# A change to a kernel

A Trainium2 kernel in raw Bass. Each change is traced through the code before it is run; then its result is given, and at the end why.

## The inputs

From the reference program:

~~~python
kernel_name = 'mk_sandwich_d1_jaxref_r8_60c4e7'
~~~

The reference program's inputs, by name, type and shape:

~~~text
L0_attn_x: float32 [2, 1024, 128]
L0_attn_Wq: float32 [128, 1024]
L0_attn_Wk: float32 [128, 1024]
L0_attn_Wv: float32 [128, 1024]
L0_attn_Wo: float32 [1024, 128]
L0_attn_bo: float32 [128]
L0_attn_rel_pos_bias: float32 [16, 128]
L0_ffn_Wfc_s: float32 [128, 512]
L0_ffn_bfc_s: float32 [512]
L0_ffn_Wproj_s: float32 [512, 128]
L0_ffn_bproj_s: float32 [128]
L0_ffn_Wr: float32 [128, 8]
L0_ffn_Wfc: float32 [8, 128, 512]
L0_ffn_bfc: float32 [8, 512]
L0_ffn_Wproj: float32 [8, 512, 128]
L0_ffn_bproj: float32 [8, 128]
~~~

## The kernel

This version passes the check below. Parts that the changes do not touch are left out, as marked.

~~~python
from contextlib import ExitStack
import concourse.bass as bass
from concourse import mybir
def transformer_block(
    nc: bass.Bass,
    x: bass.AP,
    Wqk: bass.AP,
    Wv: bass.AP,
    Wo2: bass.AP,
    bo: bass.AP,
    rel_steps: bass.AP,
    layer_bias: bass.AP,
    Wfc_s: bass.AP,
    Wproj_s: bass.AP,
    Wr: bass.AP,
    W_halves: bass.AP,
    W_bias: bass.AP,
    out: bass.AP,
):
    f32 = mybir.dt.float32
    f32r = mybir.dt.float32r
    i32 = mybir.dt.int32
    u32 = mybir.dt.uint32
    ALU = mybir.AluOpType
    ACT = mybir.ActivationFunctionType
    AX = mybir.AxisListType.X
    P = 128
    B, T, D = x.shape
    H = rel_steps.shape[1]
    HD = Wv.shape[1]
    DH = HD // H
    NB = B * T // P
    QB = T // P
    HI_BY_ACT = 3
    S = B * QB
    CH = 4
    W = CH * P
    NC = QB // CH
    E = Wr.shape[1]
    NE = E + 1
    HID = Wfc_s.shape[1]
    HB = HID // P
    NCH = NB // CH
    HALVES = 2 * E
    TS = 2 * P
    NJ = TS // P
    NT = (2 * B * T + E * (TS - 1)) // TS
    ROW = D + 2
    HI_OF_TILE = 2
    NW = 6
    NO = 4
    RE = B * T
    EA, EB = 7, 2
    ROWS = H * P * (EA + EB)
    assert ROWS >= (E - 1) * RE + (NT - RE // TS) * TS
    EPS = 1e-5
    MASKED = 1e30
    SCALE = -1.0 / DH
    NORMS = ([(0, CH * c) for c in range(NCH)] + [(n, QB * b) for b in range(B) for n in (1, 2)]
             + [(3, CH * c) for c in range(NCH)])
    norms_to = lambda n, lo: NORMS.index((n, lo)) + 1
    assert (P, D, DH, B, NC) == (128, 128, 64, 2, 2)
    LAG_PE = 2
    LAG_ACT = 2
    LAG_DVE = 2
    GROUPS = [1 if i < CH else 2 for i in range(QB)]
    G_UNIT = sum(GROUPS)
    G_HEAD = B * G_UNIT
    def group_of(s, g):
        return (s // QB) * G_UNIT + sum(GROUPS[: s % QB]) + g
    PV_SLOT = {}
    WO_SLOT = {}
    PV0 = [7, 8, 9, 9]
    PV1 = [11, 11, 11, 12, 13, 13, 14, 14]
    WO = [11, 15]
    QK = [0, 1]
    for _b in range(B):
        for _c, _pv in enumerate((PV0, PV1)):
            for _s in sorted(set(_pv)):
                PV_SLOT[QB * _b + _s] = (_b, _c, _pv.index(_s), len(_pv) - _pv[::-1].index(_s))
            WO_SLOT[QB * _b + WO[_c]] = (_b, _c)
    QK_SLOT = {QK[0]: (0, 1, 0), QK[1]: (0, 1, 1), QB + QK[0]: (1, 0, 0), QB + QK[1]: (1, 0, 1)}
    TAIL = max(WO_SLOT) + 1
    SHARED_USE = sorted([(s, "qk", n, b, half) for s, (n, b, half) in QK_SLOT.items()]
                        + [(s % S, "wo", -(s // S), b, c) for s, (b, c) in WO_SLOT.items()])
    assert len({u[0] for u in SHARED_USE}) == len(SHARED_USE)
    v_dram = nc.dram_tensor("v_scratch", (B * T, HD), f32, kind="Internal").ap()
    split_dram = nc.dram_tensor("split_scratch", (HALVES, P, 2 * HID), f32, kind="Internal").ap()
    rows_dram = nc.dram_tensor("rows_scratch", (ROWS, ROW), f32, kind="Internal").ap()
    y_dram = nc.dram_tensor("y_scratch", (2 * B * T + ROWS, D), f32, kind="Internal").ap()
    ctx = ExitStack()
    with ctx:
        def sb(name, shape, dt=f32):
            return ctx.enter_context(nc.sbuf_tensor(name, shape, dt))
        def pb(name, shape):
            return ctx.enter_context(nc.psum_tensor(name, shape, f32))
        def sem(name):
            return ctx.enter_context(nc.semaphore(name))
        x_sb = sb("x_sb", [P, NB, D])
        normed_rows = sb("normed_rows", [P, NB, ROW])
        normed = normed_rows[:, :, 0:D]
        acc = sb("acc", [P, NB, D])
        nT_hi = sb("nT_hi", [P, B * T], f32r)
        nT_lo = sb("nT_lo", [P, B * T], f32r)
        wqk = sb("wqk", [P, H, 2 * DH])
        wqk_hl = sb("wqk_hl", [P, 4 * DH], f32r)
        wqk_hi, wqk_lo = wqk_hl[:, 0:2 * DH], wqk_hl[:, 2 * DH:4 * DH]
        wv = sb("wv", [P, HD])
        wo = sb("wo", [P, H, D])
        far = sb("far", [P, H])
        bias_all = sb("bias_all", [P, H, 2 * P])
        bias_b = [sb(f"bias_{b}", [P, T]) for b in range(B)]
        q_hl = [sb(f"q_hl{b}", [P, T], f32r) for b in range(B)]
        k_hl = [sb(f"k_hl{b}", [P, 2, T], f32r) for b in range(B)]
        v_raw = [sb(f"v_raw{b}", [P, QB, DH]) for b in range(B)]
        v_hl = [sb(f"v_hl{b}", [P, QB, 2 * DH], f32r) for b in range(B)]
        probs = [sb(f"probs{r}", [P, T]) for r in range(4)]
        pT_hi = [sb(f"pT_hi{c}", [P, CH * (c + 1), W], f32r) for c in range(NC)]
        pT_lo = [sb(f"pT_lo{c}", [P, CH * (c + 1), W], f32r) for c in range(NC)]
        oT = [sb(f"oT{c}", [P, W]) for c in range(NC)]
        head_out = [sb(f"head_out{c}", [P, W]) for c in range(NC)]
        row_min = sb("row_min", [P, S])
        row_sum = sb("row_sum", [P, S])
        row_inv = sb("row_inv", [P, S])
        ident = sb("ident", [P, P])
        bo_all = sb("bo_all", [P, D])
        stats = sb("stats", [P, NB, 6])
        mv = sb("mv", [P, NB, 2])
        var_eps = sb("var_eps", [P, NB])
        warm = sb("warm", [P, 1])
        minus_half = sb("minus_half", [P, NB])
        newton = sb("newton", [P, NB])
        rstd = sb("rstd", [P, NB])
        wv_hi = pT_hi[1][:, 0:2, :].rearrange("p a b -> p (a b)")
        wv_lo = pT_lo[1][:, 0:2, :].rearrange("p a b -> p (a b)")
        wfc_raw = v_raw[0][:].rearrange("p a b -> p (a b)")
        wfc_hi, wfc_lo = pT_hi[0][:, 0, :], pT_hi[0][:, 1, :]
        wproj_raw = bias_b[0][:, 0:HB * D].rearrange("p (k d) -> p k d", d=D)
        wproj_hi = pT_hi[0][:, 2, :].rearrange("p (k d) -> p k d", d=D)
        wproj_lo = pT_hi[0][:, 3, :].rearrange("p (k d) -> p k d", d=D)
        flat = lambda a: a.rearrange("p a b -> p (a b)")
        acc_rows = lambda a, c: flat(a[:])[:, c * W:(c + 1) * W]
        half_raw = flat(normed_rows[:])[:, 0:HID]
        half_hl = flat(normed_rows[:])[:, HID:3 * HID].bitcast(f32r)
        rows = [normed_rows[:], flat(bias_all[:])[:, 0:NB * ROW].rearrange("p (t r) -> p t r", r=ROW)]
        halves = lambda a: [a[:, 0:2 * HID], a[:, 2 * HID:4 * HID]]
        tile_w = [halves(flat(k_hl[0][:])), halves(flat(k_hl[1][:])), [q_hl[0][:], q_hl[1][:]],
# ... lines 148 to 194 left out
        logit = sb("logit", [P, NB, E])
        rank = sb("rank", [P, NB, E])
        pick = [sb(f"pick{i}", [P, NB, E]) for i in range(2)]
        order = sb("order", [P, E])
        top = [sb(f"top{i}", [P, NB]) for i in range(2)]
        first = sb("first", [P, NB])
        acc_T = acc[:].rearrange("p t d -> p (t d)")
        offset = sb("offset", [P, NB])
        shift = sb("shift", [P, NB])
        score_ps = pb("score_ps", [P, 2 * T])
        trans_ps = [pb(f"trans_ps{r}", [P, W]) for r in range(2)]
        out_ps = pb("out_ps", [P, W])
        shared_ps = pb("shared_ps", [P, W])
        banks = [score_ps[:, r * W:(r + 1) * W] for r in range(4)]
        turned = [out_ps, shared_ps]
        def scores_at(i):
            return P if i == CH else 0
        def scores_of(i):
            return score_ps[:, i * W:(i + 1) * W] if i < CH else score_ps[:, (i % 2) * T + scores_at(i):(i % 2 + 1) * T]
        def scores_before(i):
            banks_of = lambda j: {j} if j < CH else {2 * (j % 2), 2 * (j % 2) + 1}
            return max(j for j in range(i - QB, i) if banks_of(j % QB) & banks_of(i)) + 1
        act_passed = sem("act_passed")
        dve_passed = sem("dve_passed")
        pool_passed = sem("pool_passed")
        x_loaded = [sem(f"x_loaded{c}") for c in range(NCH)]
        wqk_loaded = sem("wqk_loaded")
        wv_loaded = sem("wv_loaded")
        wo_loaded = sem("wo_loaded")
        bo_loaded = sem("bo_loaded")
        acc_started = sem("acc_started")
        small_loaded = sem("small_loaded")
        bias_loaded = [sem(f"bias_loaded{i}") for i in range(2)]
        var_ready = sem("var_ready")
        root_ready = sem("root_ready")
        ident_ready = sem("ident_ready")
        pool_done = sem("pool_done")
        dve_done = sem("dve_done")
        wqk_scaled = sem("wqk_scaled")
        wv_hi_done = sem("wv_hi_done")
        wv_split = sem("wv_split")
        normed_ready = sem("normed_ready")
        moe_in_ready = sem("moe_in_ready")
        offset_ready = sem("offset_ready")
        out_normed = sem("out_normed")
        nT_psum = sem("nT_psum")
        nT_hi_ready = sem("nT_hi_ready")
        nT_ready = sem("nT_ready")
        v_psum = sem("v_psum")
        v_evac_act = sem("v_evac_act")
        v_evac_dve = sem("v_evac_dve")
        v_stored = [sem(f"v_stored{r}") for r in range(4)]
        late_stored = sem("late_stored")
        zeros_ready = sem("zeros_ready")
        wqk_hi_done = sem("wqk_hi_done")
        wqk_ready = sem("wqk_ready")
        bias_ready = sem("bias_ready")
        v_loaded = [sem(f"v_loaded{b}") for b in range(B)]
        v_hi_done = sem("v_hi_done")
        v_ready = sem("v_ready")
        qk_psum = sem("qk_psum")
        qk_hi = sem("qk_hi")
        qk_lo = sem("qk_lo")
        q_copied = [sem(f"q_copied{b}") for b in range(B)]
        acc_added = sem("acc_added")
        k_copied = [sem(f"k_copied{b}") for b in range(B)]
        scores_ready = sem("scores_ready")
        far_zeroed = sem("far_zeroed")
        min_ready = sem("min_ready")
        probs_ready = sem("probs_ready")
        pT_psum = sem("pT_psum")
        pT_hi_ready = sem("pT_hi_ready")
        pT_ready = sem("pT_ready")
        inv_ready = sem("inv_ready")
        oT_psum = sem("oT_psum")
        far_used = sem("far_used")
        oT_ready = sem("oT_ready")
        wo_psum = sem("wo_psum")
        wo_scaled = sem("wo_scaled")
        moe_w_loaded = sem("moe_w_loaded")
        half_loaded = sem("half_loaded")
        half_hi_done = sem("half_hi_done")
        half_ready = sem("half_ready")
        half_stored = sem("half_stored")
        rows_emptied = sem("rows_emptied")
        empty_moved = sem("empty_moved")
        tables_ready = sem("tables_ready")
        picks_ready = sem("picks_ready")
        rank_psum = sem("rank_psum")
        before_ready = sem("before_ready")
        table_ready = sem("table_ready")
        fields_ready = sem("fields_ready")
        slots_ready = sem("slots_ready")
        rows_named = sem("rows_named")
        rows_copied = sem("rows_copied")
        dispatched = sem("dispatched")
        shared_turned = sem("shared_turned")
        shared_ready = sem("shared_ready")
        tile_w_loaded = [sem(f"tile_w_loaded{i}") for i in range(NW)]
        tile_bias_loaded = [sem(f"tile_bias_loaded{i}") for i in range(NW)]
        tile_rows_loaded = [sem(f"tile_rows_loaded{i}") for i in range(NW)]
        xT_psum = sem("xT_psum")
        xT_hi_ready = sem("xT_hi_ready")
        xT_ready = sem("xT_ready")
        tile_fc_psum = sem("tile_fc_psum")
        tile_hidden = sem("tile_hidden")
        tile_hi_act = sem("tile_hi_act")
        tile_hi_dve = sem("tile_hi_dve")
        tile_lo = sem("tile_lo")
        tile_psum = sem("tile_psum")
        yT_ready = sem("yT_ready")
        y_psum = sem("y_psum")
        y_ready = sem("y_ready")
        y_stored = [sem(f"y_stored{i}") for i in range(NO)]
        y_loaded = [sem(f"y_loaded{c}") for c in range(NCH)]
        y_summed = sem("y_summed")
        wfc_hi_done = sem("wfc_hi_done")
        wfc_ready = sem("wfc_ready")
        wr_ready = sem("wr_ready")
        logit_psum = sem("logit_psum")
        exp_ready = sem("exp_ready")
        logit_ready = sem("logit_ready")
        fc_psum = sem("fc_psum")
        wproj_hi_done = sem("wproj_hi_done")
        wproj_ready = sem("wproj_ready")
        hidden_ready = sem("hidden_ready")
        hidden_hi_act = sem("hidden_hi_act")
        hidden_hi_dve = sem("hidden_hi_dve")
        hidden_lo_ready = sem("hidden_lo_ready")
        moe_psum = sem("moe_psum")
        gated_ready = sem("gated_ready")
        result_ready = sem("result_ready")
        result_stored = sem("result_stored")
        block = ctx.enter_context(nc.Block())
        x_blocks = x.rearrange("b (t p) d -> p (b t) d", p=P)
        out_blocks = out.rearrange("b (t p) d -> p (b t) d", p=P)
        @block.sync
        def _(sp):
            def load_x(c):
                sp.dma_start(x_sb[:, CH * c:CH * (c + 1), :],
                             x_blocks[:, CH * c:CH * (c + 1), :]).then_inc(x_loaded[c], 16)
            load_x(0)
            load_x(1)
            sp.dma_start(wqk[:], Wqk).then_inc(wqk_loaded, 16)
            load_x(2)
            load_x(3)
            sp.dma_start(bias_all[:, 0:1, :], rel_steps[:, 0:1, :]).then_inc(bias_loaded[0], 16)
            sp.dma_start(bias_all[:, 1:H, :], rel_steps[:, 1:H, :]).then_inc(bias_loaded[1], 16)
            sp.dma_start(wo[:], Wo2).then_inc(wo_loaded, 16)
            sp.dma_start(wr[:], Wr).then_inc(small_loaded, 16)
            sp.dma_start(layer_bias_T[:], layer_bias).then_inc(small_loaded, 16)
            def store_v(t):
                sp.wait_ge(v_evac_act, t + 1)
                sp.wait_ge(v_evac_dve, t + 1)
                if t in v_late:
                    for half in range(2):
                        sp.dma_start(v_dram[t * P:(t + 1) * P, half * W:(half + 1) * W], v_half(t, half)).then_inc(late_stored, 16)
                else:
                    sp.dma_start(v_dram[t * P:(t + 1) * P, :], probs[t % 4][:]).then_inc(v_stored[t % 4], 16)
            def load_v(h, b):
                src = bass.AP(v_dram.tensor, h * DH + b * T * HD, [[HD, P], [P * HD, QB], [1, DH]])
                sp.dma_start(v_raw[b][:], src).then_inc(v_loaded[b], 16)
            def place_q(h, b):
                sp.wait_ge(qk_lo, h * (2 * B) + 2 * b + 2)
                for part in range(2):
                    sp.dma_start(q_hl[b][part * DH:(part + 1) * DH, :].bitcast(f32),
                                 k_hl[b][0:DH, part, :].bitcast(f32)).then_inc(q_copied[b], 16)
            def place_k(h, b):
                sp.wait_ge(q_copied[b], h * 32 + 32)
                sp.dma_start(k_hl[b][0:DH, :, :].bitcast(f32), k_hl[b][DH:P, :, :].bitcast(f32))\
                  .then_inc(k_copied[b], 16)
            def load_half(h):
                sp.dma_start(half_raw, bass.AP(W_halves.tensor, h * (P * HID), [[HID, P], [1, HID]])).then_inc(half_loaded, 16)
            def store_half(h):
                sp.wait_ge(half_ready, h + 1)
                sp.dma_start(bass.AP(split_dram.tensor, h * (P * 2 * HID), [[2 * HID, P], [1, 2 * HID]]),
                             half_hl.bitcast(f32)).then_inc(half_stored, 16)
            def store_empty(h):
                sp.wait_ge(empty_moved, h + 1)
                for rows_of, lo, n in ((empty_a, 0, EA), (empty_b, H * P * EA, EB)):
                    sp.dma_start(bass.AP(rows_dram.tensor, lo * ROW + h * (P * n * ROW), [[n * ROW, P], [1, n * ROW]]),
                                 rows_of.rearrange("p j r -> p (j r)")).then_inc(rows_emptied, 16)
            def head(h, last=False):
                if not (isinstance(h, int) and h == 0):
                    sp.wait_ge(v_ready, h * B)
                load_v(h, 1)
                place_q(h, 1)
                place_k(h, 1)
                if not last:
                    sp.wait_ge(v_ready, h * B + 1)
                    load_v(h + 1, 0)
                    place_q(h + 1, 0)
                    place_k(h + 1, 0)
                store_half(h)
                store_empty(h)
                if not last:
                    load_half(h + 1)
            for t in range(NB):
                store_v(t)
                if t == 5:
                    place_q(0, 0)
                if t == 7:
                    place_k(0, 0)
                if t == late - 1:
                    for r in range(4):
                        sp.wait_ge(v_stored[r], 16 * (QB // 4))
                    load_v(0, 0)
            for r in range(4):
                sp.wait_ge(v_stored[r], 16 * (late // 4))
            sp.wait_ge(late_stored, 16 * 2 * len(v_late))
            sp.wait_ge(nT_ready, NCH)
            load_half(0)
            head(0)
            with sp.Fori(1, H - 1) as h:
                head(h)
            head(H - 1, last=True)
            sp.wait_ge(v_ready, (H - 1) * B + 1)
            sp.wait_ge(min_ready, (H - 1) * S + QB)
            sp.dma_start(wfc_raw, Wfc_s).then_inc(moe_w_loaded, 16)
            sp.dma_start(wproj_raw, Wproj_s.rearrange("(k p) n -> p k n", p=P)).then_inc(moe_w_loaded, 16)
            def load_weights(i):
                e = sp.value_load(tile_expert_i[0:1, i:i + 1], min_val=0, max_val=E - 1)
                if i >= NW:
                    sp.wait_ge(yT_ready, i - NW + 1)
                elif i == NW - 2:
                    sp.wait_ge(fc_psum, NCH * HB)
                for part in range(2):
                    sp.dma_start(tile_w[i % NW][part].bitcast(f32),
                                 bass.AP(split_dram.tensor, e * (2 * P * 2 * HID) + part * (P * 2 * HID),
                                         [[2 * HID, P], [1, 2 * HID]])).then_inc(tile_w_loaded[i % NW], 16)
                sp.dma_start(tile_bias[:, i, :], bass.AP(W_bias.tensor, e * (P * 8), [[8, P], [1, 8]]))\
                  .then_inc(tile_bias_loaded[i % NW], 16)
            def load_rows(i):
                first_row = sp.value_load(tile_base_i[0:1, i:i + 1], min_val=0, max_val=ROWS - TS)
                if i >= NW:
                    sp.wait_ge(xT_psum, i - NW + 1)
                sp.dma_start(tile_rows[i], bass.AP(rows_dram.tensor, first_row * ROW, [[ROW, P], [P * ROW, NJ], [1, ROW]]))\
                  .then_inc(tile_rows_loaded[i % NW], 16)
            sp.wait_ge(half_stored, 16 * HALVES)
            sp.wait_ge(scores_ready, H * S)
            sp.wait_ge(oT_psum, H * B * NC)
            sp.wait_ge(table_ready, 1)
            for i in range(NW - 2):
                load_weights(i)
            sp.wait_ge(dispatched, 16 * 2 * NB)
            for i in range(NW - 2):
                load_rows(i)
            for i in range(NW - 2, NT):
                load_weights(i)
                load_rows(i)
            for i in range(NT - NO, NT):
                sp.wait_ge(y_stored[i % NO], 16 * NJ * (i // NO + 1))
            for c in range(NCH):
                for k in range(2):
                    lo = k * B * T + c * W
                    sp.dma_start(y_part[k][:, CH * c:CH * (c + 1), :],
                                 y_dram[lo:lo + W, :].rearrange("(t p) d -> p t d", p=P)).then_inc(y_loaded[c], 16)
            for c in range(NCH):
                sp.wait_ge(result_ready, c + 1)
                sp.dma_start(out_blocks[:, CH * c:CH * (c + 1), :],
                             normed[:, CH * c:CH * (c + 1), :]).then_inc(result_stored, 16)
            sp.wait_ge(result_stored, 16 * NCH)
        @block.gpsimd
        def _(pool):
            own = [0]
            def then_wait(ins):
                own[0] += 1
                ins.then_inc(pool_done, 1)
                pool.wait_ge(pool_done, own[0])
            then_wait(pool.memset(ident[:], 0.0))
            pool.affine_select(out=ident[:], in_=ident[:], compare_op=ALU.not_equal, fill=1.0, base=0,
                               pattern=[[-1, P]], channel_multiplier=1).then_inc(ident_ready, 1)
            def make_tables():
                then_wait(pool.iota(token[:], pattern=[[P, NB]], base=0, channel_multiplier=1))
                then_wait(pool.iota(count_i[:], pattern=[[1, NT]], base=0, channel_multiplier=0))
                then_wait(pool.tensor_copy(count[:], count_i[:]))
                then_wait(pool.tensor_scalar(ones[:], ident[:], 0.0, 1.0, ALU.mult, ALU.add))
                then_wait(pool.tensor_scalar(taken[:, NB * E:(NB + 1) * E], ident[:, 0:E], 0.0, None, ALU.mult))
                then_wait(pool.tensor_copy(before_me[:], ones[:]))
                then_wait(pool.affine_select(out=before_me[:], in_=before_me[:], compare_op=ALU.is_gt, fill=0.0, base=0,
                                             pattern=[[1, P]], channel_multiplier=-1))
                pool.sem_inc(tables_ready, 1)
            def make_empty():
                pool.wait_ge(wv_split, 1)
                for rows_of, lo, n in ((empty_a, 0, EA), (empty_b, H * P * EA, EB)):
                    then_wait(pool.memset(rows_of, 0.0))
                    then_wait(pool.iota(empty_dest[:, 0:n], pattern=[[1, n]], base=2 * B * T + lo, channel_multiplier=n))
                    then_wait(pool.tensor_copy(rows_of[:, :, D + 1].bitcast(i32), empty_dest[:, 0:n]))
            def move_empty(h):
                if isinstance(h, int) and h == 0:
                    pool.sem_inc(empty_moved, 1)
                    return
                pool.wait_ge(rows_emptied, h * 32)
                pool.sem_inc(pool_passed, 1)
                for rows_of, n in ((empty_a, EA), (empty_b, EB)):
                    dest = rows_of[:, :, D + 1].bitcast(i32)
                    last = pool.tensor_scalar(dest, dest, P * n, None, ALU.add)
                last.then_inc(empty_moved, 1)
            def split_half(h):
                pool.wait_ge(half_loaded, h * 16 + 16)
                if not (isinstance(h, int) and h == 0):
                    pool.sem_inc(pool_passed, 1)
                    pool.wait_ge(half_stored, h * 16)
                pool.sem_inc(pool_passed, 1)
                pool.tensor_copy(half_hl[:, 0:HID], half_raw).then_inc(half_hi_done, 1)
                pool.wait_ge(half_hi_done, h + 1)
                pool.sem_inc(pool_passed, 1)
                pool.tensor_tensor(half_hl[:, HID:2 * HID], half_raw, half_hl[:, 0:HID], ALU.subtract).then_inc(half_ready, 1)
            def root(n, lo, hi):
                pool.wait_ge(var_ready, norms_to(n, lo))
                pool.tensor_tensor(rstd[:, lo:hi], var_eps[:, lo:hi], minus_half[:, lo:hi], ALU.pow).then_inc(root_ready, 1)
            def split_wqk(h):
                pool.sem_inc(pool_passed, 1)
                pool.tensor_copy(wqk_hi, wqk[:, h, :]).then_inc(wqk_hi_done, 1)
                pool.wait_ge(wqk_hi_done, h + 1)
                pool.sem_inc(pool_passed, 1)
                pool.tensor_tensor(wqk_lo, wqk[:, h, :], wqk_hi, ALU.subtract).then_inc(wqk_ready, 1)
            def shape_bias(h):
                then_wait(pool.tensor_scalar(bias_all[:, h, :], bias_all[:, h, :], far[:, h:h + 1], SCALE,
                                             ALU.subtract, ALU.mult))
                near = bias_all[:, h, P:2 * P]
                then_wait(pool.affine_select(out=near, in_=near, compare_op=ALU.is_ge, fill=MASKED, base=0,
                                             pattern=[[-1, P]], channel_multiplier=1))
            def take_bias(h, b):
                pool.sem_inc(pool_passed, 1)
                pool.tensor_copy(bias_b[b][:, T - 2 * P:T], bias_all[:, h, :]).then_inc(bias_ready, 1)
            def zero_pads():
                for c in range(NC):
                    for part in (pT_hi, pT_lo):
                        zero = part[c][:, CH * c + CH - 1, (CH - 2) * P:(CH - 1) * P]
                        pool.tensor_scalar(zero, ident[:], 0.0, None, ALU.mult).then_inc(zeros_ready, 1)
            def split_v(h, b):
                n = h * B + b
                pool.wait_ge(v_loaded[b], h * 16 + 16)
                pool.sem_inc(pool_passed, 1)
                pool.tensor_copy(v_hl[b][:, :, 0:DH], v_raw[b][:]).then_inc(v_hi_done, 1)
                pool.wait_ge(v_hi_done, n + 1)
                pool.tensor_tensor(v_hl[b][:, :, DH:2 * DH], v_raw[b][:], v_hl[b][:, :, 0:DH],
                                   ALU.subtract).then_inc(v_ready, 1)
            def add_head(h, b, c):
                n = h * (B * NC) + b * NC + c
                pool.wait_ge(wo_scaled, n + 1)
                if isinstance(n, int) and n == 0:
                    pool.wait_ge(acc_started, B)
                else:
                    pool.wait_ge(acc_added, n)
                blocks = slice(QB * b + CH * c, QB * b + CH * (c + 1))
                pool.tensor_tensor(acc[:, blocks, :], acc[:, blocks, :],
                                   head_out[c][:].rearrange("p (t d) -> p t d", d=D), ALU.add)\
                    .then_inc(acc_added, 1)
            def slot(h, s, carried, last):
                if carried and s + S in WO_SLOT:
                    add_head(h - 1, *WO_SLOT[s + S])
                if s in WO_SLOT:
                    add_head(h, *WO_SLOT[s])
                if s == 1:
                    if carried:
                        pool.wait_ge(min_ready, h * S)
                    take_bias(h, 1)
                if s == 5:
                    pool.wait_ge(qk_psum, h * (2 * B) + 2 * B)
                    if not last:
                        split_wqk(h + 1)
                    if carried:
                        pool.wait_ge(oT_psum, h * (B * NC))
                    split_v(h, 1)
                if s == 0 and not carried:
                    pool.wait_ge(bias_loaded[1], 16)
                    then_wait(pool.tensor_copy(far[:, 1:H], bias_all[:, 1:H, 0]))
                elif not carried:
                    shape_bias(s)
                if s in (QB, QB + 1) and not carried:
                    b = s - QB
                    pool.wait_ge(bo_loaded, 16)
                    pool.wait_ge(late_stored, 16 * 2 * len(v_late))
                    pool.tensor_copy(acc[:, QB * b:QB * (b + 1), :],
                                     bo_all[:].unsqueeze(1).broadcast_to([P, QB, D])).then_inc(acc_started, 1)
                if s == QB and not last:
                    pool.wait_ge(min_ready, h * S + QB)
                    take_bias(h + 1, 0)
                if s == QB + 2:
                    split_half(h)
                if s == QB + 3:
                    move_empty(h)
                if s == QB + 5 and not last:
                    pool.wait_ge(oT_psum, h * (B * NC) + NC)
                    split_v(h + 1, 0)
            then_wait(pool.memset(minus_half[:], -0.5))
            root(0, 0, CH)
            root(0, CH, 2 * CH)
            pool.memset(bias_b[0][:, 0:T - 2 * P], 0.0).then_inc(far_zeroed, 1)
            root(0, 2 * CH, 3 * CH)
            root(0, 3 * CH, 4 * CH)
            pool.wait_ge(wqk_loaded, 16)
            pool.wait_ge(wqk_scaled, 1)
            split_wqk(0)
            pool.memset(bias_b[1][:, 0:T - 2 * P], 0.0).then_inc(far_zeroed, 1)
            zero_pads()
            make_tables()
            pool.wait_ge(nT_ready, NCH)
            make_empty()
            pool.wait_ge(bias_loaded[0], 16)
            then_wait(pool.tensor_copy(far[:, 0:1], bias_all[:, 0:1, 0]))
            shape_bias(0)
            take_bias(0, 0)
            split_v(0, 0)
            for s in range(S):
                slot(0, s, False, False)
            with pool.Fori(1, H - 1) as h:
                for s in range(S):
                    slot(h, s, True, False)
            for s in range(S):
                slot(H - 1, s, True, True)
            def split_wfc():
                pool.wait_ge(moe_w_loaded, 32)
                pool.tensor_copy(wfc_hi, wfc_raw).then_inc(wfc_hi_done, 1)
                pool.wait_ge(wfc_hi_done, 1)
                pool.tensor_tensor(wfc_lo, wfc_raw, wfc_hi, ALU.subtract).then_inc(wfc_ready, 1)
            def split_wproj():
                pool.tensor_copy(wproj_hi, wproj_raw).then_inc(wproj_hi_done, 1)
                pool.wait_ge(wproj_hi_done, 1)
                pool.tensor_tensor(wproj_lo, wproj_raw, wproj_hi, ALU.subtract).then_inc(wproj_ready, 1)
            def name_rows():
                pool.wait_ge(half_stored, 16 * HALVES)
                pool.wait_ge(rows_emptied, 32 * H)
                for i in range(2):
                    pool.tensor_scalar(rows[i][:, :, D + 1].bitcast(i32), token[:], i * B * T, None, ALU.add).then_inc(rows_named, 1)
            def dispatch(b):
                pool.wait_ge(slots_ready, b + 1)
                pool.wait_ge(fields_ready, b + 1)
                pool.wait_ge(rows_named, 2)
                pool.wait_ge(moe_in_ready, QB * (b + 1))
                for i in range(2):
                    if i:
                        pool.wait_ge(rows_copied, b + 1)
                    for t in range(QB * b, QB * (b + 1)):
                        pool.indirect_dma_start(rows_dram, bass.IndirectOffsetOnAxis(slot_u[i][:, t:t + 1], 0),
                                                rows[i][:, t, :], None).then_inc(dispatched, 16)
            def store_tile(i):
                pool.wait_ge(y_ready, i + 1)
                for j in range(NJ):
                    pool.indirect_dma_start(y_dram, bass.IndirectOffsetOnAxis(tile_rows[i][:, j, D + 1:D + 2].bitcast(u32), 0),
                                            tile_out[i % NO][:, j, :], None).then_inc(y_stored[i % NO], 16)
            name_rows()
            pool.wait_ge(small_loaded, 16 * 2)
            then_wait(pool.tensor_copy(wr_hi, wr[:]))
            pool.tensor_tensor(wr_lo, wr[:], wr_hi, ALU.subtract).then_inc(wr_ready, 1)
            root(1, 0, QB)
            for s in range(S, TAIL):
                if s in WO_SLOT:
                    if WO_SLOT[s] == (B - 1, NC - 1):
                        pool.wait_ge(oT_psum, H * B * NC - 1)
                    add_head(H - 1, *WO_SLOT[s])
            root(2, 0, QB)
            root(1, QB, NB)
            split_wfc()
            split_wproj()
            root(2, QB, NB)
            dispatch(0)
            dispatch(1)
            for i in range(NT):
                store_tile(i)
            def sum_parts(c):
                part = slice(CH * c, CH * (c + 1))
                pool.wait_ge(y_loaded[c], 32)
                pool.tensor_tensor(y_part[0][:, part, :], y_part[0][:, part, :], y_part[1][:, part, :], ALU.add).then_inc(y_summed, 1)
            for c in range(NCH):
                if c + 1 < NCH:
                    sum_parts(c + 1)
                root(3, CH * c, CH * (c + 1))
        @block.scalar
        def _(act):
            act.dma_start(wv[:], Wv).then_inc(wv_loaded, 16)
            act.dma_start(bo_all[:], bass.AP(bo.tensor, 0, [[0, P], [1, D]])).then_inc(bo_loaded, 16)
            def nT_evac(n, c):
                act.wait_ge(nT_psum, n * NCH + c + 1)
                act.activation(nT_hi[:, c * W:(c + 1) * W], trans_ps[c % 2][:], ACT.Copy)\
                   .then_inc(nT_hi_ready, 1)
            def split_qk_hi(h, b, half):
                act.wait_ge(qk_psum, h * (2 * B) + 2 * b + half + 1)
                if not (isinstance(h, int) and h == 0):
                    act.wait_ge(scores_ready, h * S + QB * b + QB - S)
                act.activation(k_hl[b][:, 0, half * W:(half + 1) * W], shared_ps[:], ACT.Copy).then_inc(qk_hi, 1)
            def copy_v(t):
                act.wait_ge(v_psum, 2 * t + 1)
                if 4 <= t < late:
                    act.wait_ge(v_stored[t % 4], 16 * (t // 4))
                act.activation(v_half(t, 0), banks[(2 * t) % 4], ACT.Copy).then_inc(v_evac_act, 1)
            act.wait_ge(ident_ready, 1)
            act.activation(warm[:], ident[:, 0:1], ACT.Exp)
            act.wait_ge(wv_loaded, 16)
            act.activation(wv_hi, wv[:], ACT.Copy).then_inc(wv_hi_done, 1)
            nT_evac(0, 0)
            nT_evac(0, 1)
            act.wait_ge(wqk_loaded, 16)
            act.activation(wqk[:, :, 0:DH], wqk[:, :, 0:DH], ACT.Copy, scale=SCALE).then_inc(wqk_scaled, 1)
            copy_v(0)
            copy_v(1)
            nT_evac(0, 2)
            copy_v(2)
            copy_v(3)
            nT_evac(0, 3)
            split_qk_hi(0, 0, 0)
            copy_v(4)
            copy_v(5)
            split_qk_hi(0, 0, 1)
            for t in range(6, NB):
                copy_v(t)
            def exp(h, s):
                n = P * (s % QB + 1)
                if isinstance(h, int) and h == 0 and s < 4:
                    act.wait_ge(v_stored[s], 16 * (late // 4))
                act.wait_ge(min_ready, h * S + s + 1)
                act.activation(probs[s % 4][:, 0:n], scores_of(s % QB)[:, 0:n], ACT.Exp,
                               bias=row_min[:, s:s + 1], scale=-1.0,
                               accum_out=row_sum[:, s:s + 1]).then_inc(probs_ready, 1)
            def split_hi(h, s):
                b, i = divmod(s, QB)
                c, q = divmod(i, CH)
                u = h * (B * NC) + b * NC + c
                used = not (isinstance(u, int) and u < NC)
                if c == 0 and q == 0 and used:
                    act.wait_ge(oT_psum, u - (NC - 1))
                for g in range(GROUPS[i]):
                    if c and used and (q == 0 or g):
                        if g and q == CH - 1:
                            act.wait_ge(oT_psum, u - (NC - 1))
                        else:
                            act.wait_ge(far_used, (h * B + b - 1) * CH + (q + 2 if g else 1))
                    k = group_of(s, g)
                    m = min(CH, i + 1 - CH * g)
                    act.wait_ge(pT_psum, h * G_HEAD + k + 1)
                    act.activation(pT_hi[c][:, CH * g:CH * g + m, q * P:(q + 1) * P],
                                   trans_ps[k % 2][:, 0:m * P].rearrange("p (m q) -> p m q", q=P),
                                   ACT.Copy).then_inc(pT_hi_ready, 1)
            def copy_oT(h, b, c, j0, j1):
                if j1 < CH * (c + 1):
                    return
                act.wait_ge(oT_psum, h * (B * NC) + b * NC + c + 1)
                if isinstance(h, int) and h == 0 and b == 0:
                    act.wait_ge(late_stored, 16 * 2 * len(v_late))
                act.activation(oT[c][:], out_ps[:], ACT.Copy).then_inc(oT_ready, 1)
# ... lines 737 to 757 left out
            def normalise_moe_in(b):
                if b == 0:
                    act.wait_ge(half_stored, 16 * HALVES)
                    act.wait_ge(rows_emptied, 32 * H)
                act.wait_ge(offset_ready, b + 1)
                for t in range(QB * b, QB * (b + 1)):
                    act.activation(normed[:, t, :], x_sb[:, t, :], ACT.Identity, bias=offset[:, t:t + 1],
                                   scale=rstd[:, t:t + 1]).then_inc(moe_in_ready, 1)
# ... lines 766 to 770 left out
            def copy_rows(b):
                blocks = slice(QB * b, QB * (b + 1))
                act.wait_ge(moe_in_ready, QB * (b + 1))
                act.activation(rows[1][:, blocks, 0:D], normed[:, blocks, :], ACT.Copy).then_inc(rows_copied, 1)
            normalise_moe_in(0)
            for c in range(NC):
# ... lines 777 to 779 left out
                def high(k):
                    act.wait_ge(hidden_ready, e * (NCH * HB) + c * HB + k + 1)
                    if k == 0 and not (isinstance(e, int) and e == 0 and c < 2):
                        act.wait_ge(moe_psum, e * NCH + c - 1)
                    act.sem_inc(act_passed, 1)
                    act.activation(hidden_hi[c % 2][k], hidden[c % 2][k], ACT.Copy).then_inc(hidden_hi_act, 1)
# ... lines 786 to 794 left out
            def exp_logits(b):
                blocks = slice(QB * b, QB * (b + 1))
                act.wait_ge(logit_ready, b + 1)
                act.activation(rank[:, blocks, :], logit[:, blocks, :], ACT.Exp).then_inc(exp_ready, 1)
# ... lines 799 to 813 left out
            def tile_in(i):
                act.wait_ge(xT_psum, i + 1)
                if i >= 2:
                    act.wait_ge(tile_fc_psum, (i - 1) * HB)
                act.activation(xT_hi[i % 2], out_ps[:, 0:TS], ACT.Copy).then_inc(xT_hi_ready, 1)
            def tile_units(i):
                def high(k):
                    act.wait_ge(tile_hidden, i * HB + k + 1)
                    if k == 0 and i >= 2:
                        act.wait_ge(tile_psum, i - 1)
                    act.activation(hidden_hi[i % 2][k][:, 0:TS], hidden[i % 2][k][:, 0:TS], ACT.Copy).then_inc(tile_hi_act, 1)
# ... lines 825 to 833 left out
            def tile_result(i):
                act.wait_ge(tile_psum, i + 1)
                if i >= 2:
                    act.wait_ge(y_psum, i - 1)
                act.activation(yT[i % 2], trans_ps[i % 2][:, 0:TS], ACT.Identity,
                               bias=tile_bias[:, i, HB:HB + 1]).then_inc(yT_ready, 1)
# ... lines 840 to 854 left out
        def _(dve):
            own = [0]
            def then_wait(ins):
                own[0] += 1
                ins.then_inc(dve_done, 1)
                dve.wait_ge(dve_done, own[0])
            def moments(src, lo, hi, first=0):
                for t in range(lo, hi):
                    last = dve.bn_stats(stats[:, t, :], src[:, t - first, :])
                then_wait(last)
                for t in range(lo, hi):
                    last = dve.bn_aggr(mv[:, t, :], stats[:, t, :])
                then_wait(last)
                dve.tensor_scalar(var_eps[:, lo:hi], mv[:, lo:hi, 1], EPS, None, ALU.add).then_inc(var_ready, 1)
            def inverse_std(n, lo, hi):
                dve.wait_ge(root_ready, norms_to(n, lo))
                r, v, t = rstd[:, lo:hi], var_eps[:, lo:hi], newton[:, lo:hi]
                then_wait(dve.tensor_tensor(t, r, r, ALU.mult))
                then_wait(dve.scalar_tensor_tensor(out=t, in0=t, scalar=-0.5, in1=v, op0=ALU.mult, op1=ALU.mult))
                then_wait(dve.scalar_tensor_tensor(out=r, in0=t, scalar=1.5, in1=r, op0=ALU.add, op1=ALU.mult))
            def normalise(dst, src, lo, hi, first=0):
                for t in range(lo, hi):
                    last = dve.tensor_scalar(dst[:, t, :], src[:, t - first, :], mv[:, t, 0:1], rstd[:, t:t + 1],
                                             ALU.subtract, ALU.mult)
                return last
            def nT_evac(n, c):
                dve.wait_ge(nT_hi_ready, n * NCH + c + 1)
                dve.tensor_tensor(nT_lo[:, c * W:(c + 1) * W], trans_ps[c % 2][:],
                                  nT_hi[:, c * W:(c + 1) * W], ALU.subtract).then_inc(nT_ready, 1)
            def split_qk_lo(h, b, half):
                cols = slice(half * W, (half + 1) * W)
                dve.wait_ge(qk_hi, h * (2 * B) + 2 * b + half + 1)
                dve.tensor_tensor(k_hl[b][:, 1, cols], shared_ps[:], k_hl[b][:, 0, cols],
                                  ALU.subtract).then_inc(qk_lo, 1)
            def copy_v(t):
                dve.wait_ge(v_psum, 2 * t + 2)
                if 4 <= t < late:
                    dve.wait_ge(v_stored[t % 4], 16 * (t // 4))
                dve.tensor_copy(v_half(t, 1), banks[(2 * t + 1) % 4]).then_inc(v_evac_dve, 1)
# ... lines 894 to 926 left out
            def split_lo(h, s):
                b, i = divmod(s, QB)
                c, q = divmod(i, CH)
                for g in range(GROUPS[i]):
                    k = group_of(s, g)
                    m = min(CH, i + 1 - CH * g)
                    dst = (slice(None), slice(CH * g, CH * g + m), slice(q * P, (q + 1) * P))
                    dve.wait_ge(pT_hi_ready, h * G_HEAD + k + 1)
                    dve.tensor_tensor(pT_lo[c][dst], trans_ps[k % 2][:, 0:m * P].rearrange("p (m q) -> p m q", q=P),
                                      pT_hi[c][dst], ALU.subtract).then_inc(pT_ready, 1)
            def invert_sums(h, b, c, j0, j1):
                if j0 > 0:
                    return
                s = QB * b + CH * c
                dve.wait_ge(probs_ready, h * S + s + CH)
                dve.reciprocal(row_inv[:, s:s + CH], row_sum[:, s:s + CH]).then_inc(inv_ready, 1)
# ... lines 943 to 977 left out
            def add_normed(b):
                lo, hi = QB * b, QB * (b + 1)
                inverse_std(1, lo, hi)
                dve.tensor_tensor(shift[:, lo:hi], mv[:, lo:hi, 0], rstd[:, lo:hi], ALU.mult)
                for t in range(lo, hi):
                    last = dve.scalar_tensor_tensor(out=x_sb[:, t, :], in0=acc[:, t, :],
                                                    scalar=rstd[:, t:t + 1], in1=x_sb[:, t, :],
                                                    op0=ALU.mult, op1=ALU.add)
                then_wait(last)
            def scale_and_offset(n, lo, hi):
                inverse_std(n, lo, hi)
                dve.scalar_tensor_tensor(out=offset[:, lo:hi], in0=mv[:, lo:hi, 0], scalar=-1.0,
                                         in1=rstd[:, lo:hi], op0=ALU.mult, op1=ALU.mult).then_inc(offset_ready, 1)
# ... lines 991 to 1017 left out
            def shared_out(c):
                cols = slice(c * W, (c + 1) * W)
                dve.wait_ge(moe_psum, c + 1)
                dve.tensor_scalar(acc_T[:, cols], trans_ps[c % 2][:], layer_bias_T[:, HB:HB + 1], None, ALU.add)\
                   .then_inc(gated_ready, 1)
            each = lambda a: a.unsqueeze(2).broadcast_to([P, QB, E])
# ... lines 1024 to 1026 left out
            def make_order():
                for k in range(E):
                    last = dve.memset(order[:, k:k + 1], float(E - k))
                then_wait(last)
                dve.wait_ge(tables_ready, 1)
                then_wait(dve.tensor_scalar(fills[:], count[:, 0:E], float(TS), None, ALU.mult))
                then_wait(dve.tensor_tensor(below[:], count[:, 0:E].unsqueeze(2).broadcast_to([P, E, E]),
                                            count[:, 0:E].unsqueeze(1).broadcast_to([P, E, E]), ALU.is_gt))
            def take_logits(b):
                blocks = slice(QB * b, QB * (b + 1))
                dve.wait_ge(logit_psum, b + 1)
                then_wait(dve.tensor_copy(logit[:, blocks, :], parts[:, blocks, 1, :]))
                then_wait(dve.tensor_tensor(logit[:, blocks, :], parts[:, blocks, 0, :], logit[:, blocks, :], ALU.add))
                then_wait(dve.tensor_reduce(top[0][:, blocks], logit[:, blocks, :], AX, ALU.max))
                dve.tensor_tensor(logit[:, blocks, :], logit[:, blocks, :], each(top[0][:, blocks]), ALU.subtract)\
                   .then_inc(logit_ready, 1)
            def choose(b):
# ... lines 1044 to 1060 left out
                for i in range(2):
                    last = dve.tensor_tensor(rows[i][:, blocks, D], top[i][:, blocks], first[:, blocks], ALU.mult)
                last.then_inc(fields_ready, 1)
                if b == 0:
# ... lines 1065 to 1120 left out
            for t in range(NB):
                dve.tensor_scalar(x_sb[:, t, :], x_sb[:, t, :], shift[:, t:t + 1], None, ALU.subtract)
            shared_out(3)
            def tile_in(i):
                dve.wait_ge(xT_hi_ready, i + 1)
                dve.tensor_tensor(xT_lo[i % 2], out_ps[:, 0:TS], xT_hi[i % 2], ALU.subtract).then_inc(xT_ready, 1)
# ... lines 1127 to 1138 left out
            def tile_result(i):
                if i >= NO:
                    dve.wait_ge(y_stored[i % NO], 16 * NJ * (i // NO))
                dve.wait_ge(y_psum, i + 1)
                for j in range(NJ):
                    last = dve.tensor_scalar(tile_out[i % NO][:, j, :], shared_ps[:, j * P:(j + 1) * P],
                                             tile_rows[i][:, j, D:D + 1], None, ALU.mult)
                last.then_inc(y_ready, 1)
            tile_in(0)
# ... lines 1148 to 1155 left out
            def out_moments(c):
                lo, hi = CH * c, CH * (c + 1)
                if c:
                    dve.wait_ge(y_summed, c)
                else:
                    dve.wait_ge(shared_ready, NCH)
                    dve.wait_ge(y_loaded[0], 32)
                    then_wait(dve.tensor_tensor(acc[:, lo:hi, :], acc[:, lo:hi, :], y_part[1][:, lo:hi, :], ALU.add))
                then_wait(dve.tensor_tensor(acc[:, lo:hi, :], acc[:, lo:hi, :], y_part[0][:, lo:hi, :], ALU.add))
                moments(acc, lo, hi)
            def add_x(c):
                lo, hi = CH * c, CH * (c + 1)
                dve.wait_ge(out_normed, c + 1)
                dve.tensor_tensor(normed[:, lo:hi, :], normed[:, lo:hi, :], x_sb[:, lo:hi, :], ALU.add)\
                   .then_inc(result_ready, 1)
# ... lines 1171 to 1180 left out
        def _(pe):
            def three(dst, w_hi, w_lo, m_hi, m_lo, start=True, stop=True):
                pe.matmul(dst, w_hi, m_hi, start=start, stop=False)
                pe.matmul(dst, w_hi, m_lo, start=False, stop=False)
                return pe.matmul(dst, w_lo, m_hi, start=False, stop=stop)
            def transposes(n, c):
                if n:
                    pe.wait_ge(moe_in_ready, CH * (c + 1))
                else:
                    pe.wait_ge(normed_ready, c + 1)
                if n or c >= 2:
                    pe.wait_ge(nT_ready, n * NCH + c - 1)
                for j in range(CH):
                    last = pe.transpose(trans_ps[c % 2][:, j * P:(j + 1) * P], normed[:, CH * c + j, :], ident[:])
                last.then_inc(nT_psum, 1)
            def project_qk(h, b, half):
                pe.wait_ge(wqk_ready, h + 1)
                cols = slice(b * T + half * W, b * T + (half + 1) * W)
                three(shared_ps[:], wqk_hi, wqk_lo, nT_hi[:, cols], nT_lo[:, cols]).then_inc(qk_psum, 1)
            pe.wait_ge(ident_ready, 1)
            def values_of_all(t):
# ... lines 1202 to 1205 left out
                for half in range(2):
                    if t >= 2:
                        pe.wait_ge(v_evac_act if half == 0 else v_evac_dve, t - 1)
                    cols, rows = slice(half * W, (half + 1) * W), slice(t * P, (t + 1) * P)
                    three(banks[(2 * t + half) % 4], nT_hi[:, rows], nT_lo[:, rows],
                          wv_hi[:, cols], wv_lo[:, cols]).then_inc(v_psum, 1)
            def keep_busy(n, bank=out_ps):
                for j in range(n):
                    pe.transpose(bank[:, (j % CH) * P:(j % CH + 1) * P], ident[:], ident[:])
# ... lines 1215 to 1289 left out
            def project_out(h, b, c, j0, j1):
                if isinstance(h, int) and h == 0 and (b, c, j0) == (0, 0, 0):
                    pe.wait_ge(wo_loaded, 16)
                if j0 == 0:
                    pe.wait_ge(oT_ready, h * (B * NC) + b * NC + c + 1)
                for j in range(j0, j1):
                    last = pe.matmul(shared_ps[:, j * P:(j + 1) * P], oT[c][:, j * P:(j + 1) * P],
                                     wo[:, h, :], start=True, stop=True)
                if j1 == CH:
                    last.then_inc(wo_psum, 1)
# ... lines 1300 to 1347 left out
            def logits(b):
                if b == 0:
                    pe.wait_ge(wr_ready, 1)
                else:
                    pe.wait_ge(logit_ready, b)
                for t in range(QB * b, QB * (b + 1)):
                    for part in (nT_hi, nT_lo):
                        last = pe.matmul(out_ps[:, 2 * E * t:2 * E * t + 4 * DH], part[:, t * P:(t + 1) * P],
                                         wqk_hl[:], start=part is nT_hi, stop=part is nT_lo)
                last.then_inc(logit_psum, 1)
            def hidden_units(e, c, i):
                for k in range(HB):
                    if not (isinstance(e, int) and e == 0 and c == 0):
                        pe.wait_ge(hidden_ready, e * (NCH * HB) + (c - 1) * HB + k + 1)
                    ws, ts = slice(k * P, (k + 1) * P), slice(c * W, (c + 1) * W)
                    three(banks[k], wfc_hi[:, ws], wfc_lo[:, ws], nT_hi[:, ts], nT_lo[:, ts])\
                        .then_inc(fc_psum, 1)
            def second_layer(e, c, i):
                pe.wait_ge(hidden_lo_ready, e * (NCH * HB) + c * HB + HB)
                if c == 0:
                    pe.wait_ge(wproj_ready, e + 1)
                if not (isinstance(e, int) and e == 0 and c < 2):
                    pe.wait_ge(gated_ready, e * NCH + c - 1)
                for k in range(HB):
                    last = three(trans_ps[c % 2][:], wproj_hi[:, k, :], wproj_lo[:, k, :],
                                 hidden_hi[c % 2][k], hidden_lo[c % 2][k], start=k == 0, stop=k == HB - 1)
                last.then_inc(moe_psum, 1)
# ... lines 1375 to 1401 left out
            def tile_in(i):
                pe.wait_ge(tile_rows_loaded[i % NW], 16 * (i // NW + 1))
                if i:
                    pe.wait_ge(xT_ready, i)
                else:
                    pe.wait_ge(shared_ready, NCH - 1)
                for j in range(NJ):
                    last = pe.transpose(out_ps[:, j * P:(j + 1) * P], tile_rows[i][:, j, 0:D], ident[:])
                last.then_inc(xT_psum, 1)
# ... lines 1411 to 1433 left out
            def tile_result(i):
                pe.wait_ge(yT_ready, i + 1)
                if i:
                    pe.wait_ge(y_ready, i)
                else:
                    pe.wait_ge(shared_ready, NCH)
                for j in range(NJ):
                    last = pe.transpose(shared_ps[:, j * P:(j + 1) * P], yT[i % 2][:, j * P:(j + 1) * P], ident[:])
                last.then_inc(y_psum, 1)
# ... lines 1443 to 1478 left out
_INS = ["x", "Wqk", "Wv", "Wo2", "bo", "rel_steps", "layer_bias", "Wfc_s", "Wproj_s", "Wr", "W_halves", "W_bias"]
def kernel(**inputs):
# ... lines 1481 to 1492 left out
    span = g["rel_pos_bias"].shape[1]
    steps = _np.clip(_np.arange(2 * span)[None, :] - _np.arange(span)[:, None] - 1, 0, span - 1)
    g["rel_steps"] = g["rel_pos_bias"][:, steps].transpose(1, 0, 2)
    g["layer_bias"] = _np.concatenate([g["bfc_s"].reshape(-1, width), g["bproj_s"].reshape(1, width)], axis=0).T
# ... lines 1497 to 1499 left out
    by_unit = g["bfc"].reshape(experts, wide // width, width)
    g["W_bias"] = _np.concatenate([by_unit, g["bproj"][:, None, :], _np.zeros_like(by_unit[:, :3])], axis=1).transpose(0, 2, 1)
    arrays, args = {}, []
    for name in _INS:
        a = _np.ascontiguousarray(g[name])
        arrays[f"in_{name}"] = a
        args.append(nc.dram_tensor(f"in_{name}", a.shape, _mybir.dt.from_np(a.dtype), kind="ExternalInput").ap())
    shape = g["x"].shape
    args.append(nc.dram_tensor("out_0", shape, _mybir.dt.float32, kind="ExternalOutput").ap())
# ... lines 1509 to 1512 left out
~~~

## The check

Each version is built for the chip and then run in the instruction-level simulator with its race detector on. The run must end, and the outputs must be finite and agree with the reference within bounds. A version can fail by a data race, a semaphore race, a deadlock, NaN or inf, wrong values, a read of memory that it has not written, or a refusal by the build. The simulator fills memory that was never written with NaN and refuses most reads of bytes that still belong to an earlier tile. The race detector takes semaphore waits and drains, with what follows from them, as order. Queue order serves between TensorE's matmuls and transposes, except in the row-tile case below; on another engine it does not order a compute instruction's write after an earlier compute instruction's read, whatever the distance. It also counts as data races, when nothing orders them, two engines on one PSUM bank and 32-partition quadrant, reads included; two matmuls from different row tiles of one tiling mode into one bank and quadrant; and two Pool instructions in which different Q7 cores both read or both write the same 16 partitions, the cores being counted from each operand's start partition. A wait on an engine's compute instruction covers its earlier compute instructions. Most reads of SBUF or PSUM bytes last written under another tensor's name are refused, padding included.

## Change 1, to the kernel above

~~~diff
--- before.py
+++ after.py
@@ -49,6 +49,7 @@
     HI_OF_TILE = 2
     NW = 6
     NO = 4
+    AHEAD = 3
     RE = B * T
     EA, EB = 7, 2
     ROWS = H * P * (EA + EB)
@@ -619,6 +620,9 @@
                 pool.wait_ge(rows_emptied, 32 * H)
                 for i in range(2):
                     pool.tensor_scalar(rows[i][:, :, D + 1].bitcast(i32), token[:], i * B * T, None, ALU.add).then_inc(rows_named, 1)
+            def behind(n):
+                if n > AHEAD:
+                    pool.wait_ge(dispatched, 16 * (n - AHEAD))
             def dispatch(b):
                 pool.wait_ge(slots_ready, b + 1)
                 pool.wait_ge(fields_ready, b + 1)
@@ -628,6 +632,7 @@
                     if i:
                         pool.wait_ge(rows_copied, b + 1)
                     for t in range(QB * b, QB * (b + 1)):
+                        behind(2 * QB * b + QB * i + t - QB * b)
                         pool.indirect_dma_start(rows_dram, bass.IndirectOffsetOnAxis(slot_u[i][:, t:t + 1], 0),
                                                 rows[i][:, t, :], None).then_inc(dispatched, 16)
             def store_tile(i):
~~~

### Trace

1. The diff, hunk by hunk.
 - Hunk 1 adds the constant `AHEAD = 3`. It names no buffer.
 - Hunk 2 adds `behind(n)` on the Pool queue: for `n > AHEAD`, `pool.wait_ge(dispatched, 16 * (n - AHEAD))`.
 - Hunk 3 calls `behind(2 * QB * b + QB * i + t - QB * b)` before each indirect scatter in `dispatch`. The scatter reads `slot_u[i]` and `rows[i]`, writes `rows_dram` and raises `dispatched` by 16. No shape, tile or bank changes.

2. Sizes. `assert (P, D, DH, B, NC) == (128, 128, 64, 2, 2)` with `NC = QB // CH` and `CH = 4` gives QB = 8, NB = 16. Each `dispatch(b)` issues 2 * 8 = 16 scatters, 32 in all, for a total of 512.

3. Does the index n count the scatters already issued? For b=0, i=0, t runs 0..7, so n = 0..7. For i=1, n = 8 + t = 8..15. For b=1, i=0, t runs 8..15 and n = 16 + t - 8 = 16..23. For i=1, n = 24..31. The index is gapless and equals the number issued before, across both calls.

4. Could a wait ask for more than can arrive? At n=4 the threshold is 16 with four scatters issued (64 possible). At n=16 it is 208 against 256. At n=31 it is 448 against 496. The threshold always lies 48 below what has been issued, and no issued scatter depends on the Pool sequencer moving on. The last scatter is reached, so SP's `sp.wait_ge(dispatched, 16 * 2 * NB)`, 512, still completes. Deadlock is closed by this arithmetic.

5. Do the new waits disturb anything downstream? `store_tile` follows both dispatches and waits on `y_ready`, reached through SP's load of rows at 512. All 32 scatters are issued before `store_tile(0)`, so no cycle forms. The operands of the scatter are as before: `rows[0]` stands behind `moe_in_ready`, `fields_ready` and `rows_named`, and `rows[1]` also behind `rows_copied`. The waits only add constraints, so they remove no data ordering.

6. Which increments can meet the new wait? Take n=4: scatters 0, 1, 2 and 3 have been issued with nothing between them, since `behind` returns without a wait for n = 0..3. All four carry `.then_inc(dispatched, 16)`. The wait for 16 is meant for scatter 0. The Trainium skill's DMA page states that 16 SDMA engines each post a +1 as their own part lands, and that two DMAs in flight sharing one semaphore let a later one's early completions fill the count for an earlier one. Some engines' +1 from scatter 1 can thus complete the 16 while part of scatter 0 is unlanded.

7. Does issue order on the single Pool queue settle it? The same page says nothing orders DMAs across the 16 engines, and that only the full count of what is in flight tells that data landed. So the increments of scatters 0..3 are mutually unordered, and the wait of 16 out of a possible 64 is met by different sets of them.

8. A middle trip: n=16, threshold 208 = 13 scatters, 16 issued. The earlier wait at n=15 was for 192, itself partial, so scatters 12..15, and on the semaphore's account even older ones, may be outstanding. The last, n=31: threshold 448 of 496. Every one of the 28 waits, n = 4..31, has this form.

9. Do printed waits elsewhere have it? `y_stored[i % NO]` is waited for at `16 * NJ * (i // NO)`, exactly what that slot's semaphore has been given by then, because tile i's stores come later. `v_stored[t % 4]` at `16 * (t // 4)` is likewise full. `rows_emptied` at `h * 32` is full, as the next pair waits for `empty_moved`. `dispatched` was waited for only at its total, 512. The streams with several in flight use per-slot semaphores; the new wait is a partial count on one shared semaphore.

10. Could the wait be harmless because no data depends on it? It protects no buffer reuse, and the values stay right: the final 512 still covers every row. That removes wrong values and a data race as outcomes. It does not alter that the wait itself can be met by different increments, which is the check's semaphore race.

11. Left out: `choose`, `find_slots`, `find_tiles` and others. None of them changes the scatter loop shown.

12. Weighing: counts, deadlock and data order hold. The fault is the partial wait on `dispatched`, first at n=4 with four unordered scatters outstanding, present on every schedule. The forecast is a semaphore race reported there.

Verdict before the run: it fails with a semaphore race (chance of passing: 8 in 100).

### Result

The version failed with a semaphore race.

~~~text
SemaphoreRace: Pool (I-1584) waits for semaphore $183 dispatched >= 16, which can be met by Pool (I-1572) (incremented it to 16) and also by Pool (I-1581) (incremented it to 64): on hardware the wait may pass after either.
~~~

## Trying a fix

Step 6 found it: Pool's I-1584 is the wait for 16 at n=4, and I-1572 and I-1581, at 16 and 64, fit scatters 0 and 3. A repair must count every scatter issued so far; pausing every fourth scatter keeps the bound of four and leaves SP's 512 valid.

~~~diff
--- before.py
+++ after.py
@@ -622,6 +622,6 @@
                     pool.tensor_scalar(rows[i][:, :, D + 1].bitcast(i32), token[:], i * B * T, None, ALU.add).then_inc(rows_named, 1)
             def behind(n):
-                if n > AHEAD:
-                    pool.wait_ge(dispatched, 16 * (n - AHEAD))
+                if n > AHEAD and n % (AHEAD + 1) == 0:
+                    pool.wait_ge(dispatched, 16 * n)
             def dispatch(b):
                 pool.wait_ge(slots_ready, b + 1)
~~~

The waits now stand at n = 4, 8 up to 28, for 64, 128 up to 448. Each equals all increments issued before it, and the later ones are ordered behind the wait, so nothing else can meet it. At most four scatters remain outstanding. No semaphore or buffer is added, issued scatters need nothing further from Pool, and the last four still bring the total to 512. The remaining risk is a fault that the first report hid. Chance of passing: 95 in 100.

The patched version passed the check.

The pass confirms the full-count wait, untested on a chip, as a cure. It orders more than the sliding window needs: each fourth scatter's successor waits for all four to land, so overlap between groups is given up. "A repair must count every scatter issued so far" is too strong: a semaphore per slot, as `v_stored[t % 4]` shows, also gives full counts. No other printed wait calls for mending.

## Why change 1 failed

The deciding rule comes from the message and from the Trainium skill's DMA page: the increments of DMAs in flight together are unordered, so a count below what they can post names none of them. An increment that such a wait did not count must be ordered after the wait or after the counted ones. Before the change, Pool did not wait for `dispatched`, and SP waited only at its total.

On a chip the partial wait could pass early, but it guards no reuse of `rows` or `slot_u`, and SP still waits for 512 before it loads rows. From the code, only the checker objects; not run on a chip.

The trace in hindsight. Step 6 decided it, and the gap of 48 in step 4 holds. One remark in step 9 is false: "The streams with several in flight use per-slot semaphores". `late_stored` collects two stores for every late block and `moe_w_loaded` two loads, each on a single semaphore; what protects them is a wait at the full count, `16 * 2 * len(v_late)` and 32. The patched version uses that same form on the one semaphore `dispatched`. Step 10's claim that values stay right fits the code, but the failing version was stopped by the race and did not test it.

To carry over. When a throttle is added to a stream of DMAs, compare each wait's threshold with everything already issued on that semaphore; a threshold below that total is safe only where the issued increments that it leaves out are ordered after those that it counts, and among unordered DMAs in flight it names none of them.
